# A change to a kernel

A Trainium2 kernel in raw Bass. Each change is traced through the code before it is run; then its result is given, and at the end why.

## The inputs

From the reference program:

~~~python
kernel_name = 'mk_seq_preln_d2_jaxref_r8_0fda52'
~~~

The reference program's inputs, by name, type and shape:

~~~text
L0_attn_x: float32 [2, 1024, 128]
L0_attn_norm_attn_w: float32 [128]
L0_attn_Wq: float32 [128, 128]
L0_attn_Wk: float32 [128, 32]
L0_attn_Wv: float32 [128, 32]
L0_attn_Wo: float32 [128, 128]
L0_attn_qn_w: float32 [8]
L0_attn_kn_w: float32 [8]
L0_attn_ssm_norm_w: float32 [128]
L0_attn_Wx: float32 [128, 320]
L0_attn_Wdt: float32 [64, 128]
L0_attn_bdt: float32 [128]
L0_attn_A_log: float32 [128, 128]
L0_attn_Dp: float32 [128]
L0_attn_Wsel: float32 [128, 128]
L0_attn_bsel: float32 [128]
L0_attn_sel_gate: float32 [128]
L0_attn_Wimp: float32 [128, 128]
L0_attn_bimp: float32 [128]
L0_attn_Wg: float32 [128, 128]
L0_attn_bg: float32 [128]
L0_attn_Wout: float32 [128, 128]
L0_attn_norm_ffn_w: float32 [128]
L0_attn_W1: float32 [128, 1024]
L0_attn_W2: float32 [512, 128]
L0_ffn_scores: float32 [512, 8]
L0_ffn_expert_weights: float32 [512, 2]
L0_ffn_expert_indices: int32 [512, 2]
L0_ffn_w1: float32 [8, 128, 512]
L0_ffn_w2: float32 [8, 512, 128]
L0_ffn_bias: float32 [128]
L1_attn_W_dq: float32 [32, 128]
L1_attn_W_uq: float32 [128, 32]
L1_attn_W_dkv: float32 [32, 128]
L1_attn_W_uk: float32 [128, 32]
L1_attn_W_uv: float32 [128, 32]
L1_attn_W_o: float32 [128, 128]
L1_ffn_w_r1: float32 [128, 32]
L1_ffn_b_r1: float32 [32]
L1_ffn_w_r2: float32 [32, 8]
L1_ffn_b_r2: float32 [8]
L1_ffn_w_h1: float32 [128, 32]
L1_ffn_b_h1: float32 [32]
L1_ffn_w_h2: float32 [32, 1]
L1_ffn_b_h2: float32 [1]
L1_ffn_expert_w1: float32 [8, 256, 64]
L1_ffn_expert_b1: float32 [8, 64]
L1_ffn_expert_w2: float32 [8, 64, 384]
L1_ffn_expert_b2: float32 [8, 384]
L1_ffn_w_s1: float32 [256, 64]
L1_ffn_b_s1: float32 [64]
L1_ffn_w_s2: float32 [64, 384]
L1_ffn_b_s2: float32 [384]
L1_ffn_shared_weight: float32 []
L1_ffn_w_f1: float32 [128, 256]
L1_ffn_b_f1: float32 [256]
L1_ffn_w_f2: float32 [256, 128]
L1_ffn_b_f2: float32 [128]
L1_ffn_integration_weight: float32 [128]
L1_ffn_mu: float32 [128]
~~~

## The kernel

This version passes the check below. Parts that the changes do not touch are left out, as marked.

~~~python
import numpy as np
import concourse.bass as bass
from concourse import mybir
from contextlib import ExitStack, contextmanager
F32 = mybir.dt.float32
BF16 = mybir.dt.bfloat16
I32 = mybir.dt.int32
ALU = mybir.AluOpType
ACT = mybir.ActivationFunctionType
AX = mybir.AxisListType
D = 128
BATCH, SEQ = 2, 1024
# ... lines 13 to 18 left out
GROUPS = 4
# ... lines 20 to 48 left out
        self.bank = [pairs[i // 2][:, i % 2, :] for i in range(8)]
# ... lines 50 to 80 left out
    def m(self, name, rows=128, lo=0, n=None):
        o = MOFF[name] + lo
        return self.mats[0:rows, o:o + (MATS[name] - lo if n is None else n)]
    def m_at(self, name, rows, cols=None):
# ... lines 85 to 87 left out
    def c(self, name, rows=128):
# ... lines 89 to 95 left out
        n[0] += 1
        ins.then_inc(sem, 1)
        eng.wait_ge(sem, n[0])
    return link
def blocks(n):
    return range(n // BLK)
def sl(i, w=BLK):
    return slice(i * w, (i + 1) * w)
Q_ORDER = [0, 0, 0, 1, 1, 1, 2, 2, 2]
K_ORDER = [0, 1, 2] * 3
def attention(k, tag, q_lin, k_lin, k_heads, v, causal, attn_t, front, units, tok=None, residual=False,
              probs=()):
    nc = k.nc
    scale = float(HD) ** -0.5
    shared = k_heads == GROUPS
    nk = 1 if shared else 4
    ROWS = 9 * HD
    MROW = ROWS
    KROWS = MROW + 3
    QT = SEQ // TILE
    UNITS = 2 * GROUPS
    CONSTS = 4 if causal else 1
    RING = 3
    COMBINE = 900
    with ExitStack() as ctx:
        qa = [k.sb(f"{tag}_qa{i}", [128, 4, SEQ], BF16, ctx) for i in range(RING)]
        ka = [k.sb(f"{tag}_ka{i}", [128, nk, SEQ], BF16, ctx) for i in range(RING)]
        probs = [*probs, *(k.sb(f"{tag}_probs{i}", [128, 2, BLK], F32, ctx) for i in range(4 - len(probs)))]
        mx = k.sb(f"{tag}_mx", [128, QT, 4], F32, ctx)
        mneg = k.sb(f"{tag}_mneg", [128, QT, 4], F32, ctx)
        mres = k.sb(f"{tag}_mres", [128, QT, 4], F32, ctx)
        mparts = k.sb(f"{tag}_mparts", [128, QT, 3, 4], BF16, ctx)
        mrow = k.sb(f"{tag}_mrow", [12, 2, BLK], BF16, ctx)
        osb = k.sb(f"{tag}_osb", [128, BLK], F32, ctx)
        rden = k.sb(f"{tag}_rden", [128, 4, 4], F32, ctx)
        if tok is None:
            tok = k.sb(f"{tag}_tok", [128, T], F32, ctx)
        attn_tok = tok[:, :].rearrange("p (t m) -> p t m", m=HEADS * HD)
        ident_b = k.sb(f"{tag}_identb", [128, 128], BF16, ctx)
        ones = k.sb(f"{tag}_ones", [3, SEQ], BF16, ctx)
        mask_kq = k.sb(f"{tag}_maskkq", [128, 128], BF16, ctx)
        mask_wide = k.sb(f"{tag}_maskwide", [128, SEQ], BF16, ctx) if causal else None
        scores_max = [p.rearrange("p h t -> p (h t)") for p in k.pair[0:2]]
        scores_exp = [k.bank[4], k.bank[5]]
        out_acc = k.bank[6]
        turned = k.bank[7]
        max_units = []
        for qt in range(QT):
            for j in range(4):
                max_units.append((qt, j, SEQ if not causal else (qt + 1) * TILE))
        exp_units = []
        for qb in range(2):
            for kt in range(QT if not causal else 4 * (qb + 1)):
                c0 = max(0, kt * TILE - qb * BLK) if causal else 0
                for hp in range(2):
                    exp_units.append((qb, kt, hp, c0))
        NM, NE = len(max_units), len(exp_units)
        half_end = [max(s for s, u in enumerate(exp_units) if u[0] == qb) for qb in range(2)]
        MID = half_end[0] + 1
        DUE = MID - 6
        weight = [1.0 if not causal else 0.36 + 0.74 * (BLK - c0) / BLK for _, _, _, c0 in exp_units]
        reached = [sum(weight[0:s]) for s in range(NE + 1)]
        cost = [n + 70 for _, _, n in max_units]
        first_half = sum(1 for u in max_units if u[0] < QT // 2)
        joined = [COMBINE if causal and n in (first_half - 1, NM - 1) else 0 for n in range(NM)]
        whole = sum(cost) + sum(joined)
        own_from = min(n for n in range(NM + 1) if sum(cost[n:]) * reached[NE] <= sum(cost) * reached[DUE + 1])
        stream = [(0, n) for n in range(own_from, NM)] + [(1, n) for n in range(own_from)]
        places, done, spent = [], 0, 0
        for place in range(2 * NE):
            upto = done
            share = reached[place // 2] + weight[place // 2] * (1 + place % 2) / 2
            while upto < NM and spent + cost[stream[upto][1]] / 2 <= whole * share / reached[NE]:
                n = stream[upto][1]
                spent += cost[n] + joined[n]
                upto += 1
            places.append(stream[done:upto])
            done = upto
        assert done == NM
        assert own_from >= first_half
# ... lines 176 to 182 stand in the diff
        ones_in = [k.sem(f"{tag}_ones_in{i}") for i in range(RING)]
        max_scored = k.sem(f"{tag}_max_scored")
        max_taken = k.sem(f"{tag}_max_taken")
        mparts_ready = [k.sem(f"{tag}_mparts_ready{h}") for h in range(2)]
        mturned = [k.sem(f"{tag}_mturned{h}") for h in range(2)]
        mrow_ready = [k.sem(f"{tag}_mrow_ready{h}") for h in range(2)]
        mrow_sent = [k.sem(f"{tag}_mrow_sent{h}") for h in range(2)]
        exp_scored = k.sem(f"{tag}_exp_scored")
        probs_ready = k.sem(f"{tag}_probs_ready")
        pv_done = k.sem(f"{tag}_pv_done")
        osb_ready = k.sem(f"{tag}_osb_ready")
        oturned = k.sem(f"{tag}_oturned")
        normed = k.sem(f"{tag}_normed")
        own_dve = k.sem(f"{tag}_own_dve")
        own_norm = k.sem(f"{tag}_own_norm")
        final_turned = k.sem(f"{tag}_final_turned")
        final_copied = k.sem(f"{tag}_final_copied")
        vst = [k.sb(f"{tag}_vst{i}", [128, QT, nk, 32], F32, ctx) for i in range(2)]
        vst_cleared = k.sem(f"{tag}_vst_cleared")
        vstaged = k.sem(f"{tag}_vstaged")
        first_of = [min(i for i, u in enumerate(units) if u[1] == b) for b in range(2)]
        front.borrow(probs, qa, ka, ident_b, const_ready)
        front.mparts_ready = mparts_ready
        def load_k(eng, i, j):
            g, b = units[i]
            heads = slice(g, g + 1) if shared else slice(4 * g, 4 * g + 4)
            eng.dma_start(ka[i % RING][HD * j:HD * j + HD, :, :], k_lin[K_ORDER[j], :, heads, sl(b, SEQ)])\
                .then_inc(loaded[i % 2], 16)
# ... lines 211 to 216 stand in the diff
                        sp.wait_ge(front.sent[b][p], 32)
                    if i < RING and p == 0:
                        front.before_ring(sp, i)
# ... lines 220 to 233 stand in the diff
                    for p in range(3):
                        load_part(i, p)
                def rows(i, half):
                    sp.wait_ge(mrow_ready[half], i + 1)
                    for p in range(3):
                        sp.dma_start(qa[i % RING][MROW + p:MROW + p + 1, :, sl(half)],
                                     mrow[4 * p:4 * p + 4, half, :]).then_inc(mrow_sent[half], 16)
                front.sync_first(sp, load_part)
                if first_of[1 - units[0][1]] == 1:
                    front.sync_second(sp)
                    load(1)
                    rows(0, 0)
                else:
                    load(1)
                    rows(0, 0)
                    front.sync_second(sp)
# ... lines 250 to 257 stand in the diff
            def _(pool):
                nc.gpsimd.memset(ones[:, :], 1.0).then_inc(ones_set, 1)
                pool.wait_ge(ones_set, 1)
                front.gpsimd_first(pool)
                nc.gpsimd.tensor_copy(ident_b[:, :], k.m("ident")).then_inc(const_ready, 1)
                if causal:
                    nc.gpsimd.tensor_copy(mask_kq[:, :], k.m("mask_kq")).then_inc(const_ready, 1)
                    nc.gpsimd.memset(mask_wide[:, 0:SEQ - TILE], 0.0).then_inc(const_ready, 1)
                    nc.gpsimd.tensor_copy(mask_wide[:, SEQ - TILE:], k.m("mask_qk")).then_inc(const_ready, 1)
                pool.wait_ge(const_ready, CONSTS)
                for i in range(2):
                    nc.gpsimd.memset(vst[i][:, :, :, :], 0.0).then_inc(vst_cleared, 1)
                    pool.wait_ge(vst_cleared, 2 * i + 1)
                    nc.gpsimd.memset(vst[i][:, :, :, HD:HD + 1], 1.0).then_inc(vst_cleared, 1)
                    pool.wait_ge(vst_cleared, 2 * i + 2)
                front.gpsimd_second(pool)
                front.gpsimd_third(pool)
            @block.tensor
            def _(pe):
                def kj(j):
                    return 0 if shared else j
                def quad(out, lhs, rhs, start=True):
                    for t in range(4):
                        last = nc.tensor.matmul(out[sl(t, 32), :], lhs[:, sl(t, 32)], rhs, start=start, stop=True,
                                                skip_group_check=True)
                    return last
                def max_unit(i, n):
                    qt, j, w = max_units[n]
                    if n == 0:
                        pe.wait_ge(loaded[i % 2], 18 * 16 * (i // 2 + 1))
                    pe.wait_ge(max_taken, NM * i + max(n - 1, 0))
                    out = scores_max[n % 2]
                    for lo in range(0, w, BLK):
                        hi = min(lo + BLK, w)
                        ins = quad(out[:, lo:hi], qa[i % RING][0:ROWS, j, sl(qt, TILE)],
                                   ka[i % RING][0:ROWS, kj(j), lo:hi])
                    ins.then_inc(max_scored, 1)
# ... lines 295 to 301 stand in the diff
                                                ident_b[:, :], start=True, stop=True)
                    last.then_inc(mturned[half], 1)
                def exp_unit(i, s, halves=(0, 1)):
                    qb, kt, hp, c0 = exp_units[s]
                    if s == 0 and 0 in halves:
                        pe.wait_ge(mrow_sent[0], 48 * (i + 1))
                        if i < RING:
                            pe.wait_ge(ones_in[i], 16)
                    if s == MID and 0 in halves:
                        pe.wait_ge(mrow_sent[1], 48 * (i + 1))
                    for jj in halves:
                        if i > 0 or s > 0:
                            pe.wait_ge(probs_ready, 2 * (NE * i + s) + jj - 1)
                        j = 2 * hp + jj
                        out = scores_exp[jj]
                        diag = causal and kt // 4 == qb
                        ins = quad(out[:, c0:BLK], ka[i % RING][0:KROWS, kj(j), sl(kt, TILE)],
                                   qa[i % RING][0:KROWS, j, qb * BLK + c0:(qb + 1) * BLK])
                        if diag:
                            ins = quad(out[:, c0:c0 + TILE], ident_b[:, :], mask_kq[:, :], start=False)
                        ins.then_inc(exp_scored, 1)
                def pv_quad(i, kt_slot, vstage, part):
                    qb, kt, _, c0 = exp_units[kt_slot]
                    if part == 0:
                        pe.wait_ge(probs_ready, 2 * (NE * i + kt_slot + 2))
                        if kt_slot == 0:
                            pe.wait_ge(vstaged, i + 1)
                        if kt_slot == 0 or kt_slot == MID:
                            pe.wait_ge(osb_ready, 2 * i + qb)
                    mid = (c0 + BLK) // 2
                    cols = slice(c0, mid) if part == 0 else slice(mid, BLK)
                    for j in range(4):
                        last = nc.tensor.matmul(out_acc[32 * j:32 * j + 32, cols], vstage[:, kt, kj(j), :],
                                                probs[(kt_slot + j // 2) % 4][:, j % 2, cols],
                                                start=kt == 0 and part == 0,
                                                stop=kt_slot + 1 == half_end[qb], skip_group_check=True)
                    if part == 1:
                        last.then_inc(pv_done, 2)
                def turn_out(i, qb):
                    pe.wait_ge(osb_ready, 2 * i + qb + 1)
                    pe.wait_ge(normed, 2 * i + qb)
# ... lines 343 to 349 stand in the diff
                def first_pass(i, place):
                    for ahead, n in places[place]:
                        if i + ahead < UNITS:
                            max_unit(i + ahead, n)
                def filler(bank):
                    quad(bank, ident_b[:, :], ident_b[:, :].unsqueeze(1).to_broadcast([128, 4, 128]))
                def body(i):
                    for s in range(NE):
                        odd = s % 2 == 1
                        if causal and i == 0 and s in (1, 2, 3, 4, 7, 8, 9, 10):
                            pe.wait_ge(mrow_ready[0 if s < 7 else 1], 1)
                            filler(turned[:, :])
                        if odd and s > 1:
                            products_with_v = (i, s - 3, vst[i % 2])
                        elif odd and i > 0:
                            products_with_v = (i - 1, NE - 2, vst[1 - i % 2])
                        else:
                            products_with_v = None
                        if products_with_v:
                            pv_quad(*products_with_v, 0)
                        exp_unit(i, s, (0,))
                        first_pass(i, 2 * s)
                        exp_unit(i, s, (1,))
                        if s == turn_at[1]:
                            turn_max(i, 1)
                        if s == turn_at[0] and i + 1 < UNITS:
                            turn_max(i + 1, 0)
# ... lines 377 to 383 stand in the diff
                front.tensor_first(pe)
                pe.wait_ge(const_ready, CONSTS)
                for n in range(own_from):
                    max_unit(0, n)
                    front.tensor_second(pe, n)
                    if n >= (own_from - 6 if causal else 8):
                        filler(scores_exp[0][:, :])
                    if n == first_half + 1:
                        turn_max(0, 0)
                for i in range(UNITS):
                    body(i)
                for part in range(2):
                    pv_quad(UNITS - 1, NE - 2, vst[1], part)
                turn_out(UNITS - 1, 1)
                pe.wait_ge(normed, 16)
                for n in range(NBLK):
                    if n >= 2:
                        pe.wait_ge(final_copied, n - 1)
                    for t in range(4):
                        last = nc.tensor.matmul(k.bank[n % 2][:, sl(t, TILE)], attn_tok[:, 4 * n + t, :],
                                                k.m("ident"), start=True, stop=True)
                    last.then_inc(final_turned, 1)
            @block.scalar
            def _(act):
                def rows(i, half):
                    act.wait_ge(mturned[half], i + 1)
                    if i > 0:
                        act.wait_ge(mrow_sent[half], 48 * i)
                    nc.scalar.copy(mrow[:, half, :], turned[0:12, :]).then_inc(mrow_ready[half], 1)
                def out_copy(i, qb):
                    act.wait_ge(pv_done, NE * i + half_end[qb] + 1)
                    act.wait_ge(oturned, 2 * i + qb)
                    nc.scalar.copy(osb[:, :], out_acc[:, :]).then_inc(osb_ready, 1)
                def body(i):
                    for s in range(NE):
                        qb, kt, hp, c0 = exp_units[s]
                        if i > 0 or s >= 4:
                            act.wait_ge(pv_done, NE * i + s - 3)
                        for jj in range(2):
                            act.wait_ge(exp_scored, 2 * (NE * i + s) + jj + 1)
                            nc.scalar.activation(probs[s % 4][:, jj, c0:BLK], scores_exp[jj][:, c0:BLK], ACT.Exp,
                                                 scale=scale).then_inc(probs_ready, 1)
                        if s == 1 and i > 0:
                            out_copy(i - 1, 1)
                        if s == MID + 1:
                            out_copy(i, 0)
                        if s == 3 and i + 1 < UNITS:
                            stage(i + 1)
                        if s == turn_at[1]:
                            rows(i, 1)
                        if s == turn_at[0] and i + 1 < UNITS:
                            rows(i + 1, 0)
                def stage(i):
                    g, b = units[i]
                    if i == 0:
                        act.wait_ge(vst_cleared, 4)
                    if i > 1:
                        act.wait_ge(pv_done, NE * (i - 1))
                    if i == first_of[b]:
                        front.v_wait(act, b)
                    heads = slice(g, g + 1) if shared else slice(4 * g, 4 * g + 4)
                    nc.scalar.copy(vst[i % 2][:, :, :, 0:HD], v[:, b * QT:(b + 1) * QT, heads, :]).then_inc(vstaged, 1)
                front.scalar_first(act)
                front.scalar_second(act)
                stage(0)
                rows(0, 0)
                front.scalar_third(act)
                for i in range(UNITS):
                    body(i)
                out_copy(UNITS - 1, 1)
                for n in range(NBLK if not residual else 0):
                    act.wait_ge(final_turned, n + 1)
                    nc.scalar.copy(attn_t[:, sl(n)], k.bank[n % 2][:, :]).then_inc(final_copied, 1)
            @block.vector
            def _(dve):
                def link(ins, value, sem=own_dve):
                    ins.then_inc(sem, 1)
                    dve.wait_ge(sem, value)
                def take_max(i, n):
                    qt, j, w = max_units[n]
                    dve.wait_ge(max_scored, NM * i + n + 1)
                    out = scores_max[n % 2][:, 0:w]
                    if causal:
                        nc.vector.tensor_tensor_reduce(out, out, mask_wide[:, SEQ - w:SEQ], 1.0, -BIG, ALU.add, ALU.max,
                                                       mx[:, qt, j:j + 1]).then_inc(max_taken, 1)
                    else:
                        nc.vector.reduce_max(mx[:, qt, j:j + 1], out, AX.X).then_inc(max_taken, 1)
                def combine(i, half):
                    base = 8 * i + 4 * half
                    qts = slice(4 * half, 4 * half + 4)
                    mn, mr, mp = mneg[:, qts, :], mres[:, qts, :], mparts[:, qts, :, :]
                    dve.wait_ge(max_taken, NM * i + (first_half if half == 0 else NM))
                    if i > 0:
                        dve.wait_ge(mturned[half], i)
                    link(nc.vector.tensor_scalar_mul(mn, mx[:, qts, :], -1.0), base + 1)
                    link(nc.vector.tensor_copy(mp[:, :, 0, :], mn), base + 2)
                    link(nc.vector.tensor_tensor(mr, mn, mp[:, :, 0, :], ALU.subtract), base + 3)
                    link(nc.vector.tensor_copy(mp[:, :, 1, :], mr), base + 4)
                    nc.vector.tensor_tensor(mp[:, :, 2, :], mr, mp[:, :, 1, :], ALU.subtract)\
                        .then_inc(mparts_ready[half], 1)
                    dve.wait_ge(mparts_ready[half], i + 1)
                def out_norm(i, qb):
                    dve.wait_ge(oturned, 2 * i + qb + 1)
                    dve.wait_ge(normed, 2 * i + qb)
                    tv = turned[:, :].rearrange("p (t j c) -> p t j c", t=4, j=4)
                    link(nc.vector.reciprocal(rden[:, :, :], tv[:, :, :, 8]), 2 * i + qb + 1, own_norm)
                    g, b = units[i]
                    t0 = b * QT + 4 * qb
                    dst = attn_tok[:, t0:t0 + 4, sl(g, 32)].rearrange("p t (j c) -> p t j c", j=4)
                    nc.vector.tensor_tensor(dst, tv[:, :, :, 0:8],
                                            rden[:, :, :].unsqueeze(3).to_broadcast([128, 4, 4, 8]), ALU.mult)\
                        .then_inc(normed, 1)
                def body(i):
                    for s in range(NE):
                        for ahead, n in places[2 * s] + places[2 * s + 1]:
                            if i + ahead < UNITS:
                                take_max(i + ahead, n)
                            if (ahead, n) == (0, NM - 1):
# ... lines 502 to 508 stand in the diff
                front.vector_first(dve)
                dve.wait_ge(const_ready, CONSTS)
                for n in range(own_from):
                    take_max(0, n)
                    front.vector_second(dve, n)
                    if n == first_half - 1:
                        combine(0, 0)
                for i in range(UNITS):
                    body(i)
                out_norm(UNITS - 1, 1)
                for n in range(NBLK if residual else 0):
                    dve.wait_ge(final_turned, n + 1)
                    nc.vector.tensor_tensor(k.x[:, sl(n)], k.x[:, sl(n)], k.bank[n % 2][:, :], ALU.add)\
                        .then_inc(final_copied, 1)
class HybridFront:
    Q_BANK = [0, 2, 1, 3]
    ROT_BANK = [1, 3, 6, 0]
    def __init__(self, k, d, ctx, scan, rall, sqc, v, attn_t):
        self.k, self.d = k, d
        self.scan, self.rall, self.sqc, self.v = scan, rall, sqc, v
        self.wn = k.sb("wn", [128, 192], ctx=ctx)
        self.rotw = k.sb("rotw", [128, 128], ctx=ctx)
        self.rotk = k.sb("rotk", [32, 32], ctx=ctx)
        self.wc = k.sb("wc", [128, 320], ctx=ctx)
        self.wkt = k.sb("wkt", [32, 128], ctx=ctx)
        self.wr = k.sb("wr", [128, 160], ctx=ctx)
        self.tq = scan.bt[:, :].rearrange("p (c t) -> p c t", c=2)
        self.tk = k.sb("rope_k", [128, 2, BLK], ctx=ctx)
        self.sqq = [scan.ct[:, sl(i)] for i in range(2)]
        self.sqk, self.y0 = scan.ct[:, sl(2)], scan.ct[:, sl(3)]
        self.ya = k.sb("norm_step", [128, BLK], ctx=ctx)
        self.rs_tok = k.sb("rs_tok", [128, NT], ctx=ctx)
        self.qparts = [scan.xparts[:, i, :] for i in range(3)]
        self.kparts = [scan.xparts[:, 3, sl(i)] for i in range(3)]
        self.stage = [k.sb(f"made_ahead{i}", [128, SEQ // TILE, TILE], ctx=ctx) for i in range(2)]
        self.q_main = [attn_t[:, sl(b)] for b in blocks(T)]
        self.q_rest = [self.stage[b // 2].rearrange("p t m -> p (t m)")[:, sl(b % 2)] for b in blocks(T)]
        self.k_main, self.k_rest = (k.sb(f"front_work{i}", [128, BLK], ctx=ctx)[:, :] for i in range(2))
        self.tables_in = k.sem("front_tables_in")
        self.scaled = k.sem("front_scaled")
        self.fold_made = k.sem("front_fold_made")
        self.fold_copied = k.sem("front_fold_copied")
        self.kturn_copied = k.sem("front_kturn_copied")
        self.wr_made = k.sem("front_wr_made")
        self.wr_ready = k.sem("front_wr_ready")
        self.stat_c_done = k.sem("front_stat_c_done")
        self.q_made = k.sem("front_q_made")
        self.sqq_ready = k.sem("front_sqq_ready")
        self.k_made = k.sem("front_k_made")
        self.sqk_ready = k.sem("front_sqk_ready")
        self.rot_made = k.sem("front_rot_made")
        self.kr_made = k.sem("front_kr_made")
        self.s_made = k.sem("front_s_made")
        self.y0_ready = k.sem("front_y0_ready")
        self.rall_ready = k.sem("front_rall_ready")
        self.cos_done = k.sem("front_cos_done")
        self.sin_done = k.sem("front_sin_done")
        self.roped = k.sem("front_roped")
        self.spread_made = k.sem("front_spread_made")
        self.unit_ready = k.sem("front_unit_ready")
        self.rest_first = k.sem("front_rest_first")
        self.rest_second = k.sem("front_rest_second")
        self.own_act = k.sem("front_own_act")
        self.own_dve = k.sem("front_own_dve")
        self.v_made = k.sem("front_v_made")
        self.rs_made = k.sem("front_rs_made")
        self.rs_copied = k.sem("front_rs_copied")
        self.v_taken = k.sem("front_v_taken")
        self.made_ahead = k.sem("front_made_ahead")
        self.kept = scan.kept
        self.scan_in = k.sem("front_scan_in")
        self.part_ready = [[k.sem(f"front_part_ready{h}{p}") for p in range(3)] for h in range(2)]
        self.sent = [[k.sem(f"front_sent{h}{p}") for p in range(3)] for h in range(2)]
    def send(self, sp, h, p):
        sp.wait_ge(self.part_ready[h][p], 2)
        sp.dma_start(self.d["q_lin"][p][:, sl(h, SEQ)], self.qparts[p][:, sl(h, SEQ)]).then_inc(self.sent[h][p], 16)
        sp.wait_ge(self.part_ready[h][p], 3)
        lin = self.d["k_lin"][p, 0:32, sl(h, SEQ)].rearrange("c (n t) -> n c t", n=2)
        sp.dma_start(lin, self.kparts[p][sl(h, 64), :]).then_inc(self.sent[h][p], 16)
    def sync_first(self, sp, load_part):
# ... lines 589 to 592 left out
        load_part(0, 0)
        self.send(sp, 0, 2)
        load_part(0, 1)
        load_part(0, 2)
# ... lines 597 to 632 left out
    def before_ring(self, sp, slot):
# ... lines 634 to 664 left out
        bank, wc = k.bank, self.wc
# ... lines 666 to 749 left out
        bank = k.bank
# ... lines 751 to 797 left out
        bank = k.bank
# ... lines 799 to 845 left out
        rows = slice(0, 64)
# ... lines 847 to 918 left out
def prepare(k, d, ctx, x_in, consts_in, rest_in, scan, hc, rall, sqc):
# ... lines 920 to 980 left out
    with nc.Block() as block:
        @block.tensor
        def _(pe):
            def product(what, b):
# ... lines 985 to 992 left out
                elif what == "z":
# ... lines 994 to 996 left out
                elif what == "sel":
                    ins = nc.tensor.matmul(out[:, :], k.m("Wsel"), x, start=True, stop=True)
                elif what == "B":
                    ins = nc.tensor.matmul(out[:, :], k.m("Wx", lo=R_DT, n=N_STATE), x, start=True, stop=True)
                elif what == "C":
                    ins = nc.tensor.matmul(out[:, :], k.m("Wx", lo=R_DT + N_STATE, n=N_STATE), x, start=True, stop=True)
                elif what == "imp":
                    pe.wait_ge(xg_ready, b + 1)
                    ins = nc.tensor.matmul(out[:, :], k.m("Wimp"), xg[:, sl(b)], start=True, stop=True)
                elif what == "g":
                    ins = nc.tensor.matmul(out[:, :], k.m("Wg"), xg[:, sl(b)], start=True, stop=True)
                elif what == "r1":
# ... lines 1009 to 1181 left out
def scan_states(k, ctx, scan, dt_rows, ahead, ssm_in):
# ... lines 1183 to 1219 left out
    UNITS = 16
    STEPS = D // UNITS
# ... lines 1222 to 1231 left out
    with nc.Block() as block:
        @block.sync
        def _(sp):
            def load(b, jj, n):
                row = dt_rows[bass.ds(32 * (n % 4) + 4 * jj + n // 4, 1), b * SEQ:(b + 1) * SEQ]
                u = UNITS * step_of(b, jj) + n
                if n + 2 in AHEAD_UNITS:
                    q = AHEAD_UNITS.index(n + 2)
                    place = NA * step_of(b, jj) + q
                    after(sp, ua_turned, place - 2, place, 3)
                    source = ahead[bass.ds(NA * (jj + STEPS * b) + q, 1)].rearrange("n p t m -> (n p) t m")
                    sp.dma_start(ua[q % 3][:, :, :], source).then_inc(ua_arrived[q % 3], 16)
                after(sp, decay_ready, u - 3, u, 4)
                sp.dma_start(dt[n % 4][:, :], row.to_broadcast([128, SEQ])).then_inc(dt_arrived[n % 4], 16)
            for b in range(2):
                for n in range(UNITS):
                    load(b, 0, n)
                with sp.Fori(1, STEPS) as jj:
                    for n in range(UNITS):
                        load(b, jj, n)
        @block.tensor
        def _(pe):
            def fill(b, jj, n):
                s = step_of(b, jj)
                u = UNITS * s + n
# ... lines 1257 to 1279 left out
            def reduce(b, jj, jp, h):
                s = step_of(b, jj)
                if h == 0:
                    pe.wait_ge(col_ready, 4 * s + jp + 1)
                    pe.wait_ge(hc_ready, UNITS * s + 4 * jp + 4)
# ... lines 1285 to 1299 left out
            def step(b, jj, last):
                first = isinstance(jj, int) and jj == 0
                for n in range(UNITS):
                    if n % 2 == 1:
# ... lines 1304 to 1309 left out
                        elif not first:
                            reduce(b, jj - 1, 3, h)
                        elif b == 1:
# ... lines 1313 to 1315 left out
                    if n + AHEAD < UNITS:
                        fill(b, jj, n + AHEAD)
                    elif not last:
                        fill(b, jj + 1, n + AHEAD - UNITS)
                    elif b == 0:
                        fill(1, 0, n + AHEAD - UNITS)
# ... lines 1322 to 1334 left out
        def _(act):
            nc.scalar.activation(k.warm[:, :], k.m("ident")[0:1, 0:1], ACT.Exp)
            def columns(b, jj):
                s = step_of(b, jj)
                after(act, decay_ready, UNITS * s, s, 1)
# ... lines 1340 to 1345 left out
            def decay(b, jj, n):
                jp, g = n // 4, n % 4
                s = step_of(b, jj)
                u = UNITS * s + n
# ... lines 1350 to 1360 left out
            def step(b, jj):
                columns(b, jj)
                for n in range(UNITS):
# ... lines 1364 to 1371 left out
        def _(dve):
            nc.vector.memset(zero[:, :], 0.0).then_inc(zeroed, 1)
            def unit(b, jj, n):
                s = step_of(b, jj)
                u = UNITS * s + n
# ... lines 1377 to 1383 left out
                elif n in AHEAD_UNITS:
# ... lines 1385 to 1399 left out
            for b in range(2):
                for n in range(UNITS):
# ... lines 1402 to 1404 left out
                with dve.Fori(1, STEPS) as jj:
                    for n in range(UNITS):
# ... lines 1407 to 1409 left out
        def _(pool):
# ... lines 1411 to 1415 left out
            def unit(b, jj, n):
                s = step_of(b, jj)
                u = UNITS * s + n
# ... lines 1419 to 1426 left out
            for b in range(2):
                for n in range(UNITS):
                    unit(b, 0, n)
                with pool.Fori(1, STEPS) as jj:
                    for n in range(UNITS):
                        unit(b, jj, n)
class MiddleFront:
# ... lines 1434 to 1450 left out
        self.rows = k.sb("moe_rows", [3 * EXPERTS, MOE_T], BF16, ctx)
# ... lines 1452 to 1500 left out
    def borrow(self, probs, qa, ka, ident_b, const_ready):
# ... lines 1502 to 1512 left out
        for slot in (2, 1):
            pieces = [t[slot].rearrange("p h t -> p (h t)")[:, sl(i, SEQ)] for t in (qa, ka) for i in range(4)]
# ... lines 1515 to 1522 left out
    def sync_first(self, sp, load_part):
# ... lines 1524 to 1530 left out
        for p in range(3):
            load_part(0, p)
# ... lines 1533 to 1557 left out
    def before_ring(self, sp, slot):
        for p in range(3 if slot else 0):
            sp.wait_ge(self.sent[2 - slot][p], 32)
# ... lines 1561 to 1563 left out
    def group_stats(self, n, members):
        nc, k = self.k.nc, self.k
        for i, slot in enumerate(members):
            last = nc.tensor.matmul(k.bank[n][sl(i, 32), :], k.m("mean128").to_broadcast([128, 32]), self.csq[slot],
# ... lines 1568 to 1571 left out
        rows = sl(i, 32)
# ... lines 1573 to 1583 left out
    def tensor_first(self, pe):
        k, nc = self.k, self.k.nc
        bank, order, NC = k.bank, self.GLU_ORDER, self.CHUNKS
# ... lines 1587 to 1674 left out
        def weights(e):
            if e >= 2:
                pe.wait_ge(self.weighted, 4 * (e - 1))
            elif e == 1:
# ... lines 1679 to 1749 left out
    def scalar_first(self, act):
        k, nc = self.k, self.k.nc
        bank, order, NC = k.bank, self.GLU_ORDER, self.CHUNKS
# ... lines 1753 to 1762 left out
        def centred_square(i, n, slot):
# ... lines 1764 to 1766 left out
            nc.scalar.activation(self.csq[slot], bank[n][:, :], ACT.Square).then_inc(self.csq_ready, 1)
# ... lines 1768 to 1853 left out
    def vector_first(self, dve):
        k, nc = self.k, self.k.nc
        bank, order, NC = k.bank, self.GLU_ORDER, self.CHUNKS
# ... lines 1857 to 1909 left out
        def keep(i, n, slot):
            dve.wait_ge(self.csq_ready, i + 1)
            nc.vector.tensor_copy(self.c_kept[slot], bank[n][:, :]).then_inc(self.c_copied, 1)
# ... lines 1913 to 1919 left out
        def normed(i, n, out, slot, sem):
            dve.wait_ge(self.spread_made, i + 1)
            dve.wait_ge(self.c_copied, max(i + 1, 3))
            nc.vector.tensor_tensor(out, self.c_kept[slot], bank[n][:, :], ALU.mult).then_inc(sem, 1)
        self.keep, self.group_newton, self.normed = keep, group_newton, normed
# ... lines 1925 to 1957 left out
        normed(0, 6, self.hs, 0, self.hs_ready)
        normed(1, 7, k.hn[:, sl(2)], 1, self.hn_ready)
        normed(2, 4, k.hn[:, sl(3)], 2, self.hn_ready)
        add(3)
        for n in range(EXPERTS * NC):
# ... lines 1963 to 1986 left out
            if n == 23:
                normed(3, 7, k.hn[:, sl(1)], 0, self.hn_ready)
# ... lines 1989 to 1992 left out
    def vector_second(self, dve, n):
# ... lines 1994 to 1996 left out
        if n == 14:
            self.normed(4, 6, k.hn[:, sl(0)], 1, self.hn_ready)
# ... lines 1999 to 2009 left out
def refine(k, d, ctx, y):
# ... lines 2011 to 2084 left out
    normed = k.sem("route_normed")
# ... lines 2086 to 2104 left out
    WIDE = 2 * (PAIRS + 1)
    RING = WIDE + 2
    RINGS = RING * (NBLK - 1)
# ... lines 2108 to 2138 left out
    with nc.Block() as block:
        @block.tensor
        def _(pe):
# ... lines 2142 to 2167 left out
            def router():
                for b in range(NBLK):
                    pe.wait_ge(normed, b + 1)
# ... lines 2171 to 2205 left out
            def ring(first, count):
                for n in range(first, first + count):
                    b, r = 1 + n // RING, n % RING
# ... lines 2209 to 2215 left out
            def hidden(u, lo=0, hi=PAIRS + 1):
# ... lines 2217 to 2219 left out
                if u == 0:
                    pe.wait_ge(normed, NBLK)
# ... lines 2222 to 2235 left out
            def control(u, comp, s):
# ... lines 2237 to 2252 left out
                for p in range(PAIRS):
# ... lines 2254 to 2259 left out
                    elif count and p % 2:
# ... lines 2261 to 2329 left out
        def _(act):
# ... lines 2331 to 2349 left out
            def ring(first, count):
                for n in range(first, first + count):
                    b, r = 1 + n // RING, n % RING
# ... lines 2353 to 2452 left out
        def _(dve):
            link = linker(dve, own_dve)
            def normalise():
# ... lines 2456 to 2462 left out
                for b in range(NBLK):
                    dve.wait_ge(norms_spread, b + 1)
                    dve.wait_ge(c_copied, b + 1)
                    nc.vector.tensor_tensor(xi[:, sl(b)], c_kept[b], k.bank[(5, 6, 7, 0)[b]][:, :], ALU.mult)\
                        .then_inc(normed, 1)
# ... lines 2468 to 2513 left out
            def mask(u):
# ... lines 2515 to 2517 left out
                elif u < NBLK:
                    dve.wait_ge(ring_copied, RING * u)
# ... lines 2520 to 2679 left out
def build_program(nc, d, y):
    with ExitStack() as ctx:
        k = Core(nc, ctx)
        scratch = {}
        for name, rows in (("q", HEADS), ("k", HEADS)):
# ... lines 2685 to 2708 left out
        with ExitStack() as layer:
            attn_t = k.sb("attn_t", [128, T], ctx=layer)
            ssm_in = k.sb("ssm_in", [128, T], ctx=layer)
            with ExitStack() as kept:
                scan = ScanInputs(k, kept, ahead_kept)
                with ExitStack() as normed:
                    rall = k.sb("norms", [128, BLK], ctx=normed)
                    sqc = [k.sb(f"centred_squares{i}", [128, 2, BLK], ctx=normed) for i in range(2)]
# ... lines 2717 to 2830 left out
~~~

## The check

Each version is built for the chip and then run in the instruction-level simulator with its race detector on. The run must end, and the outputs must be finite and agree with the reference within bounds. A version can fail by a data race, a semaphore race, a deadlock, NaN or inf, wrong values, a read of memory that it has not written, or a refusal by the build. The simulator fills memory that was never written with NaN and refuses most reads of bytes that still belong to an earlier tile.

## Change 1, to the kernel above

~~~diff
--- before.py
+++ after.py
@@ -176,7 +176,10 @@
         def slot_of(unit):
             return next(p for p in range(2 * NE) if unit in places[p]) // 2
         done_half = [slot_of((1, first_half - 1)), slot_of((0, NM - 1))]
-        turn_at = [done_half[0] + 2, max(done_half[1] + 2, 4)]
+        turn_at = [done_half[0] + 2, done_half[1] + 2]
+        OUT_AT = 5 if causal else 3
+        LOAD_SLOT = [5, 14, 18] if causal else [13, 19, 23]
+        LOAD_SPAN = [6, 4, 4]
         loaded = [k.sem(f"{tag}_loaded{i}") for i in range(2)]
         const_ready = k.sem(f"{tag}_const")
         ones_set = k.sem(f"{tag}_ones_set")
@@ -211,6 +214,10 @@
         with nc.Block() as block:
             @block.sync
             def _(sp):
+                def pace(i, p, n):
+                    if i >= 2:
+                        slot = LOAD_SLOT[p] + n * LOAD_SPAN[p] // 6
+                        sp.wait_ge(exp_scored, 2 * (NE * (i - 2) + slot))
                 def load_part(i, p):
                     g, b = units[i]
                     if i == first_of[b]:
@@ -220,14 +227,17 @@
                         sp.wait_ge(ones_set, 1)
                         sp.dma_start(ka[i][MROW:KROWS, :, :], ones[:, :].unsqueeze(1).to_broadcast([3, nk, SEQ]))\
                             .then_inc(ones_in[i], 16)
-                    elif p == 0:
-                        sp.wait_ge(exp_scored, 2 * NE * (i - RING + 1))
                     if i >= 2 and p == 0:
                         sp.wait_ge(loaded[i % 2], 18 * 16 * (i // 2))
+                    done = 0
                     for j in range(9):
                         if K_ORDER[j] == p:
+                            pace(i, p, done)
+                            done += 1
                             load_k(sp, i, j)
                         if Q_ORDER[j] == p:
+                            pace(i, p, done)
+                            done += 1
                             sp.dma_start(qa[i % RING][HD * j:HD * j + HD, :, :],
                                          q_lin[Q_ORDER[j], :, 4 * g:4 * g + 4, sl(b, SEQ)]).then_inc(loaded[i % 2], 16)
                 def load(i):
@@ -250,8 +260,13 @@
                 for i in range(UNITS):
                     rows(i, 1)
                     if i + 2 < UNITS:
-                        load(i + 2)
-                    if i + 1 < UNITS:
+                        load_part(i + 2, 0)
+                    if causal and i + 1 < UNITS:
+                        rows(i + 1, 0)
+                    if i + 2 < UNITS:
+                        load_part(i + 2, 1)
+                        load_part(i + 2, 2)
+                    if not causal and i + 1 < UNITS:
                         rows(i + 1, 0)
                 front.sync_third(sp)
             @block.gpsimd
@@ -295,7 +310,9 @@
                 def turn_max(i, half):
                     pe.wait_ge(mparts_ready[half], i + 1)
                     if i > 0:
-                        pe.wait_ge(normed, 2 * i - 1 + half)
+                        pe.wait_ge(normed, 2 * i - 1 + (half if not causal else 0))
+                    if causal and half == 1:
+                        pe.wait_ge(mrow_ready[0], i + 1)
                     for t in range(4):
                         last = nc.tensor.matmul(turned[0:12, sl(t, TILE)],
                                                 mparts[:, 4 * half + t, :, :].rearrange("p a j -> p (a j)"),
@@ -343,7 +360,7 @@
                     if qb == 0:
                         pe.wait_ge(mrow_ready[1], i + 1)
                     elif i + 1 < UNITS:
-                        pe.wait_ge(mrow_ready[0], i + 2)
+                        pe.wait_ge(mrow_ready[1 if causal else 0], i + 2)
                     for t in range(4):
                         last = quad(turned[:, sl(t, TILE)], osb[:, sl(t, TILE)], k.m("ident"))
                     last.then_inc(oturned, 1)
@@ -377,7 +394,7 @@
                         first_pass(i, 2 * s + 1)
                         if products_with_v:
                             pv_quad(*products_with_v, 1)
-                        if s == 3 and i > 0:
+                        if s == OUT_AT and i > 0:
                             turn_out(i - 1, 1)
                         if s == MID + 3:
                             turn_out(i, 0)
@@ -502,7 +519,7 @@
                                 combine(i, 1)
                             if (ahead, n) == (1, first_half - 1) and i + 1 < UNITS:
                                 combine(i + 1, 0)
-                        if s == 3 and i > 0:
+                        if s == OUT_AT and i > 0:
                             out_norm(i - 1, 1)
                         if s == MID + 3:
                             out_norm(i, 0)
~~~

### Trace

1. The hunks in order.
- `turn_at[1]` loses its floor of 4. `OUT_AT`, `LOAD_SLOT` and `LOAD_SPAN` are new Python constants.
- `pace` makes the sync queue wait on `exp_scored` before ring loads.
- `load_part` loses the wait `2 * NE * (i - RING + 1)` and paces each of its `qa`/`ka` DMAs.
- The sync loop splits `load(i + 2)` around `rows(i + 1, 0)` in the causal case.
- `turn_max` waits on a lower `normed` when causal, plus `mrow_ready[0]` for half 1. It writes `turned`, bank 7.
- `turn_out` with qb = 1 waits on `mrow_ready[1]` when causal.
- `turn_out(i - 1, 1)` and `out_norm(i - 1, 1)` move from slot 3 to `OUT_AT`.

2. Causal constants. Half 0 has 4 kt × 2 = 8 exp units and half 1 has 8 × 2 = 16, so NE = 24, MID = 8, DUE = 2. NM = 32 and first_half = 16. The cost is 128(qt+1)+70, four times each, which sums to 20672. With two joined 900s, whole = 22472. The weights of half 0 are 1.1, 0.915, 0.73, 0.545, each twice, giving 6.58. Half 1 gives 8.8 + 6.58. So reached[24] = 21.96 and reached[3] = 3.115.

3. `own_from`: sum(cost[n:]) must be at most 20672 × 3.115 / 21.96 = 2932. Two units of qt 7 cost 2188 and three cost 3282, so own_from = 30. The stream starts (0,30), (0,31), (1,0).

4. Places, with whole / reached[NE] = 1023.3. Place 0 has share 0.55, limit 563, and 547 fits, so (0,30) goes there and spent = 1094. Place 1 has limit 1126 against 1641, so nothing is taken. Place 2 has share 1.65, limit 1688 against 1641, so (0,31) goes there. slot_of((0,31)) = 1, hence done_half[1] = 1. The old turn_at[1] was max(3, 4) = 4; the new one is 3. The removed floor was therefore active in the causal case.

5. turn_at[0]: spent before (1,15) is 3088 + 5658 = 8746, plus 291 = 9037, a share of 8.83. Place 19 has 8.78 and place 20 has 9.33, so the slot is 10 and turn_at[0] = 12.

6. Ring reuse. Does the removed wait leave a slot unguarded? For i = 3, p = 0, n = 0, `pace` waits for 2 × (24 × 1 + 5) = 58, above the old 48. For i = 7 it is 2 × (120 + 5) = 250 against 240. Each part issues six DMAs (three K, three Q), so n runs 0..5 and the slots are 5..10, 14..17 and 18..21. Every value exceeds the last exp read of unit i-3. Non-causal slots start at 13 with NE = 32, also above it. The removed wait is covered by `sp.wait_ge(exp_scored, 2 * (NE * (i - 2) + slot))`.

7. Can the pacing hang? In causal trip i = 0, `rows(0, 1)` needs ACT slot 3, and load_part(2, 0) needs scores up to slot 10 of unit 0. PE reaches those once mrow_sent[1] arrives from `rows(0, 1)`, which is issued earlier. `rows(1, 0)` follows and feeds the start of unit 1. Parts 1 and 2 need slots up to 21 of unit 0, with nothing from unit 1. Max unit (2, 0) is in the stream of body(1). Middle trips have the same shape, and trips 6 and 7 skip the loads. Non-causal `rows(i + 1, 0)` waits behind slot 26 of 32, before unit i+1. No cycle appears in the printed queues.

8. Uses of `turned` in the causal case for i > 0: turn_max(i,1) at 3, turn_out(i-1,1) at 5, turn_out(i,0) at 11, turn_max(i+1,0) at 12. The first needs out_norm(i-1,0) finished (normed 2i-1) and the rows(i,0) copy finished (`pe.wait_ge(mrow_ready[0], i + 1)`). Both are waited for. turn_out(i-1,1) then waits on mrow_ready[1] ≥ i+1. turn_out(i,0) waits on normed 2i, which is out_norm(i-1,1). turn_max(i+1,0) waits on normed 2i+1. This rotation is consistent, and unit 7's last turn_out waits on normed 15.

9. `turned` has another writer, the filler of unit 0:
`if causal and i == 0 and s in (1, 2, 3, 4, 7, 8, 9, 10):`
`pe.wait_ge(mrow_ready[0 if s < 7 else 1], 1)`
`filler(turned[:, :])`.
Does it still avoid the half-1 rows? PE at i = 0, s = 3 does the filler, pv part 0, exp 3 half 0, max units, exp 3 half 1, then `turn_max(0, 1)`, which writes turned[0:12] and raises mturned[1]. The rest of slot 3 is max units and pv part 1. At s = 4 the filler waits only for mrow_ready[0] ≥ 1, which turn_max(0, 1) has already required, and then overwrites all of bank 7 with identity products.

10. The reader is ACT `rows(0, 1)` at its slot 3: it waits mturned[1] ≥ 1 and then does `nc.scalar.copy(mrow[:, half, :], turned[0:12, :])`, raising mrow_ready[1]. Does any PE wait between turn_max(0,1) and the slot 4 filler imply that copy? first_pass waits on `max_taken`, a DVE count. `pv_quad` part 1 has no wait. The filler's own wait is on mrow_ready[0]. DVE's max work does not depend on this ACT copy. None of them orders it, and PE's order alone says nothing about ACT. Formerly turn_max(0,1) sat at slot 4 after that slot's filler, and the next filler, at 7, waits on mrow_ready[1]; the floor of 4 kept that arrangement.

11. The write and the read therefore touch the same rows of bank 7 without order. The Trainium skill's PSUM page says a TensorE write together with a ScalarE read on one bank and quadrant is a collision, and that the chip does not arbitrate. If the filler lands first, the max rows of half 1 become identity values as well. ACT also has both slot 3 activations and `stage(1)` before this copy, so PE is likely to reach the filler first.

12. Non-causal: the fillers on `turned` do not run, and its `normed` and mrow waits keep their old form. DUE = 10 puts its turn_at[1] well above 4, so the dropped floor does nothing there. The callers' `causal` arguments stand in lines left out, but the code carries a causal branch tuned by these constants.

13. Weighing: ring reuse, sync queue order and the steady rotation of bank 7 are covered. The one fault is the slot 4 filler in unit 0 against ACT's `rows(0, 1)`, unordered on every schedule. The race detector is expected to report it before any value comparison; wrong values would be the second possibility.

Verdict before the run: it fails with a data race (chance of passing: 5 in 100).

### Result

The version failed with a data race.

~~~text
PsumBankConflict: PSUM bank conflict (core 0): Activation READ(banks6_7) and the earlier PE WRITE(banks6_7) both use PSUM bank 7, partitions 0-31, and nothing orders them: the earlier instruction is PE instruction #8531 and engine Activation is only synchronized with PE instructions through #8518.
Prior Instruction I-15535 :  PE Matmult wait:S[attn1_mrow_ready0]>=1 out=[dt.float32@banks6_7_set+512:[[1024, 32], [1, 512]]] in=[dt.bfloat16@attn1_identb_set:[[128, 128], [0, 4], [1, 128]], dt.bfloat16@attn1_identb_set:[[128, 128], [1, 32]]] start_tensor_calc=True stop_tensor_calc=True tile_size=(128, 32) tile_position=(0, 0) 
Current Instruction I-21549 : ACT TensorCopy wait:S[attn1_mturned1]>=1 out=[dt.bfloat16@attn1_mrow_set+512:[[1024, 12], [1, 512]]] in=[dt.float32@banks6_7_set+512:[[1024, 12], [1, 512]]]  update:S[attn1_mrow_ready1]++1
~~~

## Trying a fix

Step 10 found it. PE instruction #8531, waiting for `attn1_mrow_ready0`, is the filler of slot 4; the reader waiting for `attn1_mturned1` is ACT `rows(0, 1)`, synchronized with PE only through #8518. The filler must follow `mrow_ready[1]` once `turn_max(0, 1)` has run at slot 3.

~~~diff
--- before.py
+++ after.py
@@ -375,5 +375,5 @@
                         odd = s % 2 == 1
                         if causal and i == 0 and s in (1, 2, 3, 4, 7, 8, 9, 10):
-                            pe.wait_ge(mrow_ready[0 if s < 7 else 1], 1)
+                            pe.wait_ge(mrow_ready[0 if s <= turn_at[1] else 1], 1)
                             filler(turned[:, :])
                         if odd and s > 1:
~~~

With `turn_at[1]` = 3, the slot 4 filler waits for the increment on ACT's copy out of bank 7; slots 1 to 3 precede the turn. The new risk is a deadlock: ACT must finish slot 3 and `stage(1)` first. Slot 3 scores are already issued and `stage(1)` has no `pv_done` wait, though `front.v_wait` is left out. It likely rests on front work queued before the bodies. A fault hidden later in the run remains possible. Chance of passing: 87 in 100.

The patched version passed the check.

The pass confirms that ordering the slot 4 filler after ACT's copy removes the race without a deadlock in the simulator; the patched version was not run on a chip. The patch cures the fault and keeps every line of the change. It gives up the slot 4 filler's freedom to run before ACT's slot 3 copy. Taking slot 4 out of the filler's list should also remove this race, since the next filler, at 7, waits on `mrow_ready[1]` (not run). The forecast's reading of `front.v_wait` guessed at left-out lines.

## Why change 1 failed

The rule is in the Trainium skill's PSUM page and in the message: accesses by two engines to one bank and quadrant must be ordered. Before the change, the floor of 4 put `turn_max(0, 1)` after the slot 4 filler, and the next filler, at 7, waited on `mrow_ready[1]`.

A chip could be harmed too: an overlap raises PSUM_COLLISION, and a filler landing first replaces the max rows with identity values (not run).

The trace in hindsight. Steps 4, 9 and 10 decided it. The recounts hold: whole 22472, reached[24] 21.96, own_from 30, turn_at[0] 12, and paced waits 58 against 48 and 250 against 240. The race at bank 7 is settled by the message. The patched version keeps the new pacing, sync order and normed waits, so its pass bears out steps 6 to 8 in the simulator only. Step 12 rested on callers that are left out; the `attn1` names with the filler's wait show that a causal call is made.

To carry over. When a scheduled slot for a PSUM write moves earlier, check every other writer of that bank between the new slot and the reader's completion, including dummy fillers whose slot list and wait were fixed for the old position.
